# A change to a kernel

A Trainium2 kernel in Tile. Each change is traced through the code before it is run; then its result is given, and at the end why.

## The inputs

The reference program's inputs, by name, type and shape:

~~~text
L0_attn_x: float32 [16, 256, 128]
L0_attn_Wq: float32 [128, 128]
L0_attn_bq: float32 [128]
L0_attn_Wl: float32 [128, 32]
L0_attn_bl: float32 [32]
L0_attn_Wk: float32 [32, 128]
L0_attn_bk: float32 [128]
L0_attn_Wv: float32 [32, 128]
L0_attn_bv: float32 [128]
L0_attn_Wo: float32 [128, 128]
L0_attn_bo: float32 [128]
L0_ffn_Wqkv: float32 [6, 128, 3072]
L0_ffn_q_scale: float32 [6, 64]
L0_ffn_k_scale: float32 [6, 64]
L0_ffn_Wo: float32 [6, 1024, 128]
L0_ffn_ln_g: float32 [6, 128]
L0_ffn_ln_b: float32 [6, 128]
L0_ffn_W1: float32 [6, 128, 682]
L0_ffn_b1: float32 [6, 682]
L0_ffn_W2: float32 [6, 341, 128]
L0_ffn_b2: float32 [6, 128]
L1_attn_in_proj_w: float32 [644, 128]
L1_attn_conv_w: float32 [384, 4]
L1_attn_conv_b: float32 [384]
L1_attn_init_states: float32 [4, 64, 64]
L1_attn_dt_bias: float32 [4]
L1_attn_A_log: float32 [4]
L1_attn_D: float32 [4]
L1_attn_norm_w: float32 [256]
L1_attn_out_proj_w: float32 [128, 256]
L1_ffn_wqkv: float32 [2, 128, 1536]
L1_ffn_q_scale: float32 [2, 64]
L1_ffn_k_scale: float32 [2, 64]
L1_ffn_wo: float32 [2, 512, 128]
L1_ffn_ln_g: float32 [2, 128]
L1_ffn_ln_b: float32 [2, 128]
L1_ffn_w1: float32 [2, 128, 682]
L1_ffn_b1: float32 [2, 682]
L1_ffn_w2: float32 [2, 341, 128]
L1_ffn_b2: float32 [2, 128]
~~~

## The kernel

This version passes the check below. Parts that the changes do not touch are left out, as marked.

~~~python
from contextlib import ExitStack, contextmanager
import numpy as np
import concourse.bass as bass
import concourse.tile as tile
from concourse import mybir
from concourse._compat import with_exitstack
from concourse.masks import make_identity
F32 = mybir.dt.float32
BF16 = mybir.dt.bfloat16
I32 = mybir.dt.int32
AF = mybir.ActivationFunctionType
ALU = mybir.AluOpType
AX = mybir.AxisListType
P = 128
B = 16
S = 256
T = B * S
NBLK = T // P
TT = 512
NTT = T // TT
E = 64
HID = 341
CHUNKS = [(0, 128), (128, 128), (256, 85)]
HIDDEN = -1.0e30
EPS = 1e-5
class Stack:
    def __init__(self, ctx, tc):
        self.tc, self.nc = tc, tc.nc
        nc = tc.nc
        self.const = ctx.enter_context(tc.tile_pool(name="const", bufs=1))
        self.pools, self.wides = None, None
        self.small = ctx.enter_context(tc.tile_pool(name="small", bufs=4))
        self.norm = ctx.enter_context(tc.tile_pool(name="norm", bufs=2))
        self.n = 0
        c = self.const
        self.ident = c.tile([P, P], F32, name="ident")
        make_identity(nc, self.ident)
        self.mean_w = c.tile([P, P], F32, name="mean_w")
        nc.gpsimd.memset(self.mean_w, 1.0 / P)
        self.neg_half = c.tile([P, 32], F32, name="neg_half")
        nc.gpsimd.memset(self.neg_half, -0.5)
        self.tiny = c.tile([P, 32], F32, name="tiny")
        nc.gpsimd.memset(self.tiny, 1e-24)
        self.ident_bf = c.tile([P, P], BF16, name="ident_bf")
        nc.vector.tensor_copy(self.ident_bf, self.ident)
        self.center = c.tile([P, P], F32, name="center")
# ... lines 47 to 50 left out
    def banks(self):
        with ExitStack() as stack:
            pool = lambda kind: stack.enter_context(
                self.tc.tile_pool(name=f"ps_{kind}", bufs=2, space=bass.MemoryType.PSUM)
            )
            self.pools = {kind: pool(kind) for kind in ("mm", "s", "t", "o")}
            yield
            self.pools = None
    @contextmanager
    def pairs(self):
        with self.tc.tile_pool(name="ps_wide", bufs=1, space=bass.MemoryType.PSUM) as pool:
            self.wides = pool
            yield
            self.wides = None
    @contextmanager
    def resident_x(self, load):
        with self.tc.tile_pool(name="x", bufs=1) as pool:
            self.x = pool.tile([P, T], F32, name="x")
            if load:
                for t in range(NTT):
                    self.nc.sync.dma_start(self.x[:, bass.ts(t, TT)], self.xd[:, bass.ts(t, TT)])
            yield
            for t in range(NTT):
                self.nc.sync.dma_start(self.xd[:, bass.ts(t, TT)], self.x[:, bass.ts(t, TT)])
            self.x = None
    def wide(self, kind, what):
        return self.wides.tile([P, 1024], F32, tag=f"wide_{kind}", name=self.name(what))
    def ps(self, kind):
        if self.wides is not None:
            return self.wide(kind if kind in ("t", "o") else "t", kind)[:, 0:512]
        return self.pools[kind].tile([P, 512], F32, tag=kind, name=self.name(kind))
    def add_shifted(self, what, b, t0, n):
        for rows, off in ((slice(0, 64), 0), (slice(64, P), 1)):
            c0 = self.pad + t0 + off
            ys = self.y[rows, b, c0 : c0 + n]
            self.nc.vector.tensor_add(ys, ys, what[rows])
    def name(self, what):
        self.n += 1
        return f"{what}_{self.n}"
    def evac(self, out, in_):
        self.n += 1
        if self.n % 2:
            self.nc.vector.tensor_copy(out, in_)
        else:
            self.nc.scalar.copy(out, in_)
    def rsqrt(self, out, in_):
        self.nc.gpsimd.tensor_tensor(out, in_, self.neg_half[:, : in_.shape[1]], ALU.pow)
    def token_rsqrt_of_mean(self, squares, weight, eps):
        nc = self.nc
        n = squares[0].shape[1] // P
        ps = self.ps("o")
        for b in range(n):
            for i, sq in enumerate(squares):
                nc.tensor.matmul(
                    ps[:, b : b + 1],
                    sq[:, b * P : (b + 1) * P],
                    weight,
                    start=(i == 0),
                    stop=(i == len(squares) - 1),
                )
        var = self.small.tile([P, 4], F32, tag="var", name=self.name("var"))
        nc.vector.tensor_scalar_add(var[:, :n], ps[:, :n], eps)
        rstd = self.small.tile([P, 4], F32, tag="rstd", name=self.name("rstd"))
        self.rsqrt(rstd[:, :n], var[:, :n])
        pb = self.ps("mm")
        for b in range(n):
            nc.tensor.transpose(
                pb[:, b * P : (b + 1) * P], rstd[:, b : b + 1].to_broadcast([P, P]), self.ident
            )
        return pb
    def layernorm(self, out, h):
        nc = self.nc
        pm = self.ps("mm")
        nc.tensor.matmul(pm, self.mean_w, h, start=True, stop=True)
        cen = self.norm.tile([P, TT], F32, tag="cen", name=self.name("cen"))
        nc.vector.tensor_sub(cen, h, pm)
        sq = self.norm.tile([P, TT], F32, tag="sqn", name=self.name("sqn"))
        nc.gpsimd.tensor_mul(sq, cen, cen)
        pb = self.token_rsqrt_of_mean([sq], self.mean_w[:, 0:1], EPS)
        nc.vector.tensor_mul(out, cen, pb)
    def normed(self, out):
        for t in range(NTT):
            sl = bass.ts(t, TT)
            self.layernorm(out[:, sl], self.x[:, sl])
def load_x(k, x):
    nc = k.nc
    with k.tc.tile_pool(name="xload", bufs=1) as pool:
        xt = pool.tile([P, NBLK, P], F32, name="xt")
        src = x.rearrange("b s d -> (b s) d").rearrange("(c p) d -> p c d", p=P)
        for q in range(NTT):
            nc.sync.dma_start(xt[:, 4 * q : 4 * q + 4, :], src[:, 4 * q : 4 * q + 4, :])
        for q in range(NTT):
            pt = k.ps("t")
            for j in range(4):
                nc.tensor.transpose(pt[:, j * P : (j + 1) * P], xt[:, 4 * q + j, :], k.ident)
            k.evac(k.x[:, q * TT : (q + 1) * TT], pt)
@with_exitstack
def latent_attention(ctx: ExitStack, k: Stack, w):
    nc = k.nc
    H, D, LAT = 16, 8, 32
    SCALE = D**-0.5
    wp = ctx.enter_context(k.tc.tile_pool(name="la_w", bufs=1))
    work = ctx.enter_context(k.tc.tile_pool(name="la", bufs=2))
    deep = ctx.enter_context(k.tc.tile_pool(name="la_deep", bufs=3))
    wq = wp.tile([P, 4, 4, 32], F32, name="wq")
    wk = wp.tile([LAT, 4, 4, 32], F32, name="wk")
    bq = wp.tile([P, 4], F32, name="bq")
    bk = wp.tile([P, 4], F32, name="bk")
    for t in (wq, wk, bq, bk):
        nc.gpsimd.memset(t, 0.0)
    wl = wp.tile([P, LAT], F32, name="wl")
    wv = wp.tile([LAT, P], F32, name="wv")
    wo = wp.tile([P, P], F32, name="wo")
    bl = wp.tile([LAT, 1], F32, name="bl")
    bo = wp.tile([P, 1], F32, name="bo")
    bv = wp.tile([P, P], F32, name="bv")
    nc.sync.dma_start(wl, w["Wl"])
    nc.sync.dma_start(bl, w["bl"].unsqueeze(1))
    for g in range(4):
        cols = slice(32 * g, 32 * g + 32)
        nc.sync.dma_start(wq[:, g, :, 0:D], w["Wq"][:, cols].rearrange("p (r d) -> p r d", d=D))
        nc.sync.dma_start(wk[:, g, :, 0:D], w["Wk"][:, cols].rearrange("p (r d) -> p r d", d=D))
    for r in range(4):
        for bt, name in ((bq, "bq"), (bk, "bk")):
            nc.sync.dma_start(
                bt[32 * r : 32 * r + D, :],
                w[name].rearrange("(g r d) -> r d g", r=4, d=D)[r],
            )
    nc.sync.dma_start(wv, w["Wv"])
    nc.sync.dma_start(bv, w["bv"].partition_broadcast(P))
    nc.sync.dma_start(wo, w["Wo"])
    nc.sync.dma_start(bo, w["bo"].unsqueeze(1))
    xn = wp.tile([P, T], F32, name="xn")
    k.normed(xn)
    for t in range(NTT):
        sl = bass.ts(t, TT)
        pl = k.ps("mm")
        nc.tensor.matmul(pl[0:LAT, :], wl, xn[:, sl], start=True, stop=True)
        lat = work.tile([LAT, TT], F32, tag="lat", name=k.name("lat"))
        nc.scalar.activation(lat, pl[0:LAT, :], AF.Identity, bias=bl)
        qT = work.tile([P, 4, TT], F32, tag="qT", bufs=3, name=k.name("qT"))
        kT = work.tile([P, 4, TT], F32, tag="kT", name=k.name("kT"))
        for g in range(4):
            pq = k.ps("mm")
            nc.tensor.matmul(
                pq, wq[:, g].rearrange("p r d -> p (r d)"), xn[:, sl], start=True, stop=True
            )
            nc.vector.tensor_scalar(qT[:, g, :], pq, bq[:, g : g + 1], SCALE, ALU.add, ALU.mult)
            pk = k.ps("mm")
            nc.tensor.matmul(
                pk, wk[:, g].rearrange("p r d -> p (r d)"), lat, start=True, stop=True
            )
            nc.scalar.activation(kT[:, g, :], pk, AF.Identity, bias=bk[:, g : g + 1])
        v = work.tile([P, 4, P], F32, tag="v", name=k.name("v"))
        pv = k.ps("mm")
        for c in range(4):
            nc.tensor.matmul(
                pv[:, c * P : (c + 1) * P], lat[:, c * P : (c + 1) * P], wv, start=True, stop=True
            )
        nc.vector.tensor_add(
            v, pv.rearrange("p (c d) -> p c d", d=P), bv.unsqueeze(1).to_broadcast([P, 4, P])
        )
        oT = work.tile([P, TT], F32, tag="oT", name=k.name("oT"))
        pot = k.ps("mm")
        for c in range(4):
            s0 = (c // 2) * S
            po = k.ps("o")
            sums = k.small.tile([P, H], F32, tag="sums", name=k.name("sums"))
            for r in range(4):
                rows = slice(32 * r, 32 * r + D)
                for gp in range(2):
                    heads = [8 * gp + r, 8 * gp + 4 + r]
                    pss = k.ps("s").rearrange("p (h j) -> p h j", h=2)
                    for i in range(2):
                        nc.tensor.matmul(
                            pss[:, i, :],
                            qT[rows, 2 * gp + i, c * P : (c + 1) * P],
                            kT[rows, 2 * gp + i, s0 : s0 + S],
                            start=True,
                            stop=True,
                        )
                    nmax = k.small.tile([P, 2], F32, tag="nmax", name=k.name("nmax"))
                    nc.vector.tensor_reduce(nmax, pss, AX.X, ALU.max, negate=True)
                    pr = deep.tile([P, 2, S], F32, tag="pr", name=k.name("pr"))
                    for i, h in enumerate(heads):
                        nc.scalar.activation(
                            pr[:, i, :],
                            pss[:, i, :],
                            AF.Exp,
                            bias=nmax[:, i : i + 1],
                            accum_out=sums[:, h : h + 1],
                        )
                    pt = k.ps("t").rearrange("p (h j i) -> p h j i", h=2, j=2)
                    for i in range(2):
                        for j in range(2):
                            nc.tensor.transpose(
                                pt[:, i, j, :], pr[:, i, j * P : (j + 1) * P], k.ident
                            )
                    prT = deep.tile([P, 2, 2, P], F32, tag="prT", name=k.name("prT"))
                    k.evac(prT, pt)
                    for i, h in enumerate(heads):
                        for j in range(2):
                            nc.tensor.matmul(
                                po[:, h * D : (h + 1) * D],
                                prT[:, i, j, :],
                                v[:, (c // 2) * 2 + j, h * D : (h + 1) * D],
                                start=(j == 0),
                                stop=(j == 1),
                            )
            rs = k.small.tile([P, H], F32, tag="rs", name=k.name("rs"))
            nc.vector.reciprocal(rs, sums)
            o = work.tile([P, H, D], F32, tag="o", name=k.name("o"))
            nc.vector.tensor_mul(
                o,
                po[:, 0:P].rearrange("p (h d) -> p h d", d=D),
                rs.unsqueeze(2).to_broadcast([P, H, D]),
            )
            nc.tensor.transpose(
                pot[:, c * P : (c + 1) * P], o.rearrange("p h d -> p (h d)"), k.ident
            )
        k.evac(oT, pot)
        px = k.ps("mm")
        nc.tensor.matmul(px, wo, oT, start=True, stop=True)
        nc.vector.scalar_tensor_tensor(k.x[:, sl], px, bo, k.x[:, sl], ALU.add, ALU.add)
def window_mask(nc, once, W):
    raw = once.tile([P, 2, 2 * W], F32, name="mask_f32")
    nc.gpsimd.memset(raw, 0.0)
    for c in range(P // W):
        rows = raw[c * W : (c + 1) * W]
        for base, mult, step in ((0, -1, 1), (W, 1, -1)):
            nc.gpsimd.affine_select(
                out=rows,
                in_=rows,
                compare_op=ALU.is_ge,
                fill=HIDDEN,
                base=base,
                pattern=[[0, 2], [step, 2 * W]],
                channel_multiplier=mult,
            )
    nc.gpsimd.memset(raw[0:W, 0, 0:W], HIDDEN)
    mask = once.tile([P, 2, 2 * W], BF16, name="mask")
    nc.vector.tensor_copy(mask, raw)
    return mask
def rsqrt_of(k, n2, n):
    nc = k.nc
    x = k.small.tile([P, 32], F32, tag="rx", name=k.name("rx"))[:, 0:n]
    y = k.small.tile([P, 32], F32, tag="ry", name=k.name("ry"))[:, 0:n]
    t = k.small.tile([P, 32], F32, tag="rt", name=k.name("rt"))[:, 0:n]
    nc.vector.tensor_max(x, n2, k.tiny[:, 0:n])
    nc.vector.tensor_scalar(y.bitcast(I32), x.bitcast(I32), 1, None, ALU.logical_shift_right)
    nc.vector.tensor_scalar(
        y.bitcast(I32), y.bitcast(I32), -1.0, float(0x5F3759DF), ALU.mult, ALU.add
    )
    for _ in range(3):
        nc.gpsimd.tensor_mul(t, y, y)
        nc.gpsimd.tensor_mul(t, t, x)
        nc.gpsimd.tensor_scalar(t, t, -0.5, 1.5, ALU.mult, ALU.add)
        nc.gpsimd.tensor_mul(y, y, t)
    return y
class Attention:
    def __init__(self, k, pools, H, W, wqkv, wo, tab, mask, values):
        self.k, self.H, self.W = k, H, W
        self.work, self.deep = pools
        self.wqkv, self.wo, self.tab, self.mask = wqkv, wo, tab, mask
        self.NP = H // 2
        self.KS = 2 * W
        self.NC = P // W
        self.vt, self.vc = values
        self.rots, self.kT, self.qT, self.v, self.pr, self.prT, self.o, self.oT = (
            {} for _ in range(8)
        )
    def run(self):
        stages = (
            (0, self.scores),
            (2, self.project),
            (2, self.values),
            (0, self.weights),
            (1, self.transposes),
            (0, self.apply),
            (0, self.output),
        )
        for i in range(-2, NBLK):
            for ahead, stage in stages:
                if 0 <= i + ahead < NBLK:
                    stage(i + ahead)
    def project(self, n):
        k, nc, H, NP = self.k, self.k.nc, self.H, self.NP
        b, blk = divmod(n, 2)
        HE = H * E
        half = E // 2
        c0 = self.W + blk * P
        lhs = k.y[:, b, c0 : c0 + P]
        n2 = k.small.tile([P, 2, H], F32, tag="n2", name=k.name("n2"))
        rots = []
        for which in range(2):
            pq = k.wide("q", "pq")
            for c in range(HE // 512):
                col = which * HE + c * 512
                nc.tensor.matmul(
                    pq[:, c * 512 : (c + 1) * 512],
                    lhs,
                    self.wqkv[:, col : col + 512],
                    start=True,
                    stop=True,
                )
            pq = pq[:, 0:HE]
            sq = self.deep.tile([P, H, E], F32, tag="sq", name=k.name("sq"))
            nc.scalar.activation(sq.rearrange("p h e -> p (h e)"), pq, AF.Square)
            rot = self.work.tile([P, H, E], F32, tag=f"rot{which}", name=k.name("rot"))
            t2 = self.deep.tile([P, H, 2, half], F32, tag="t2", name=k.name("t2"))
            cos = self.tab[:, 2 * which, blk, :].unsqueeze(1)
            sin = self.tab[:, 2 * which + 1, blk, :].rearrange("p (i e) -> p i e", i=2)
            nc.vector.tensor_mul(
# ... lines 364 to 381 left out
    def transposes(self, n):
        k, nc, NP = self.k, self.k.nc, self.NP
        b, blk = divmod(n, 2)
        if blk == 0:
            self.kT[b] = self.work.tile([P, NP, S], F32, tag="kT", name=k.name("kT"))
        kT = self.kT[b]
        qT = self.qT[n] = self.work.tile([P, NP, P], F32, tag="qT", name=k.name("qT"))
        rots = self.rots.pop(n)
        for rot, dst in ((rots[0], qT), (rots[1], kT[:, :, blk * P : (blk + 1) * P])):
# ... lines 391 to 395 left out
    def values(self, n):
        k, nc, H, W = self.k, self.k.nc, self.H, self.W
        b, blk = divmod(n, 2)
        HE = H * E
        t0 = W + blk * P
        vt, vc = self.vt[n % 3], self.vc[n % 3]
        pv = k.wide("o", "pv")
        wv = self.wqkv[:, 2 * HE : 3 * HE]
# ... lines 404 to 407 left out
        G = wv.shape[1]
# ... lines 409 to 430 left out
    def scores(self, n):
        k, nc, W, NP, KS = self.k, self.k.nc, self.W, self.NP, self.KS
        b, blk = divmod(n, 2)
        qT, kT = self.qT.pop(n), self.kT[b]
        ps = k.wide("s", "s")
# ... lines 436 to 458 left out
        nm = k.small.tile([P, 2, NP], F32, tag="nm", name=k.name("nm"))
        nc.vector.tensor_reduce(nm, sc, AX.X, ALU.max, negate=True)
        pr = self.pr[n] = self.deep.tile([P, NP, 2, KS], F32, tag="pr", name=k.name("pr"))
# ... lines 462 to 466 left out
        pr = pr.rearrange("p c i j -> p (c i j)")
        nc.scalar.activation(pr, pr, AF.Exp)
    def weights(self, n):
        k, nc = self.k, self.k.nc
        pr = self.pr.pop(n).rearrange("p c i j -> p (c i j)")
        pt = k.wide("t", "pt").rearrange("p (g i) -> p g i", i=P)
        for g in range(8):
            nc.tensor.transpose(pt[:, g, :], pr[:, g * P : (g + 1) * P], k.ident)
        prT = self.prT[n] = self.deep.tile([P, 8, P], F32, tag="prT", name=k.name("prT"))
        nc.scalar.copy(prT, pt)
    def apply(self, n):
        k, nc, W, NP = self.k, self.k.nc, self.W, self.NP
        prT, v = self.prT.pop(n), self.v.pop(n)
        o = self.o[n] = self.deep.tile([P, NP, 2, E], F32, tag="o", name=k.name("o"))
        for c0 in range(0, NP, 4):
            po = k.wide("o", "po").rearrange("p (i n) -> p i n", i=2)[:, :, 0 : 4 * (E + 1)]
            po = po.rearrange("p i (c e) -> p i c e", e=E + 1)
            for c in range(4):
                for ch in range(self.NC):
                    for par in range(2):
                        if W == 64:
                            rows, g = slice(0, P), 2 * (c0 + c) + par
                        else:
                            rows, g = slice(64 * par, 64 * par + 64), c0 + c
                        nc.tensor.matmul(
                            po[ch * W : (ch + 1) * W, par, c, :],
                            prT[rows, g, ch * W : (ch + 1) * W],
                            v[rows, ch, g, :],
                            start=True,
                            stop=True,
                        )
            rs = k.small.tile([P, 2, 4], F32, tag="rs", name=k.name("rs"))
            nc.vector.reciprocal(rs, po[:, :, :, E])
            nc.vector.tensor_mul(
                o[:, c0 : c0 + 4].rearrange("p c i e -> p i c e"),
                po[:, :, :, 0:E],
                rs.unsqueeze(3).to_broadcast([P, 2, 4, E]),
            )
    def output(self, n):
        k, nc, NP = self.k, self.k.nc, self.NP
        b, blk = divmod(n, 2)
        if blk == 0:
            self.oT[b] = self.work.tile([P, NP, S], F32, tag="oT", bufs=1, name=k.name("oT"))
        oT, o = self.oT[b], self.o.pop(n)
        pt = k.wide("t", "pt")[:, 0 : NP * P].rearrange("p (c t) -> p c t", t=P)
# ... lines 512 to 516 left out
        py = k.wide("o", "py")[:, 0:S]
# ... lines 518 to 522 left out
def ffn_norm(k, deep, t):
    nc = k.nc
    h = k.y[:, 2 * t : 2 * t + 2, k.pad : k.pad + S]
    ps = k.wide("ts"[t % 2], "pm")
    pm, pv = ps[:, 0:TT], ps[:, TT : TT + 4]
    nc.tensor.matmul(pm.rearrange("p (n s) -> p n s", s=S), k.center, h, start=True, stop=True)
    sq = k.norm.tile([P, TT], F32, tag="sqn", name=k.name("sqn"))
    nc.scalar.activation(sq, pm, AF.Square)
    cen = k.norm.tile([P, TT], F32, tag="cen", name=k.name("cen"))
# ... lines 532 to 536 left out
    var = k.small.tile([P, 4], F32, tag="var", name=k.name("var"))
    nc.vector.tensor_scalar_add(var, pv, EPS)
    rstd = k.small.tile([P, 4], F32, tag="rstd", name=k.name("rstd"))
# ... lines 540 to 545 left out
    xn = deep.tile([P, TT], F32, tag="xn", name=k.name("xn"))
    nc.vector.tensor_mul(xn, cen, pb)
    return xn
def feed_forward(k, pools, w1, w2, b1, b2, t, xn):
    nc = k.nc
    work, deep = pools
    ga = work.tile([P, 3, TT], F32, tag="ga", bufs=1, name=k.name("ga"))
    for c, (c0, n) in enumerate(CHUNKS):
# ... lines 554 to 558 left out
        gl = deep.tile([P, TT], F32, tag="gl", name=k.name("gl"))
# ... lines 560 to 563 left out
    py = k.wide("o", "py")[:, 0:TT]
    for c, (_, n) in enumerate(CHUNKS):
        nc.tensor.matmul(py, w2[0:n, c, :], ga[0:n, c, :], start=(c == 0), stop=(c == 2))
    for rows, off in ((slice(0, 64), 0), (slice(64, P), 1)):
        c0 = k.pad + off
# ... lines 569 to 573 left out
def local_transformer(ctx: ExitStack, k: Stack, w, H, W, rope, depth, out=None):
    nc = k.nc
    NP = H // 2
    once = ctx.enter_context(k.tc.tile_pool(name=f"lt{W}_once", bufs=1))
    wp = ctx.enter_context(k.tc.tile_pool(name=f"lt{W}_w", bufs=2))
    work = ctx.enter_context(k.tc.tile_pool(name=f"lt{W}_work", bufs=2))
    deep = ctx.enter_context(k.tc.tile_pool(name=f"lt{W}_deep", bufs=2))
    pools = (work, deep)
    k.pad = W
    k.y = once.tile([P, B, W + S + 1], F32, name="y")
    nc.gpsimd.memset(k.y[:, :, 0 : W + 1], 0.0)
    mask = window_mask(nc, once, W)
    rt = once.tile([P, 4, 2, E], F32, name="rt")
    for i in range(4):
        nc.sync.dma_start(rt[:, i], rope[i].rearrange("(c p) e -> p c e", p=P))
    cols = {}
    for name in ("ln_g", "ln_b", "b2"):
        cols[name] = once.tile([P, depth], F32, name=f"c_{name}")
        nc.sync.dma_start(cols[name], w[name].rearrange("l p -> p l"))
    b1 = once.tile([P, depth, 6], F32, name="b1")
    for i in range(6):
        c0, n = CHUNKS[i % 3]
# ... lines 596 to 598 left out
    vt = [once.tile([P, groups, 8, E + 1], F32, name=f"vt{i}") for i in range(3)]
    vc = [once.tile([P, P // W, 8, E + 1], F32, name=f"vc{i}") for i in range(3)]
# ... lines 601 to 603 left out
    for t in range(NTT):
        xn = deep.tile([P, TT], F32, tag="xn", name=k.name("xn"))
        xt = deep.tile([P, TT], F32, tag="xt", name=k.name("xt"))
        nc.sync.dma_start(xt, k.xd[:, bass.ts(t, TT)])
        k.layernorm(xn, xt)
        for rows, off in ((slice(0, 64), 0), (slice(64, P), 1)):
# ... lines 610 to 613 left out
    for l in range(depth):
        wqkv = wp.tile([P, 3 * H * E], F32, tag="wqkv", bufs=1, name=k.name("wqkv"))
# ... lines 616 to 618 left out
        sc = wp.tile([P, 4, E], F32, tag="sc", name=k.name("sc"))
# ... lines 620 to 625 left out
        wo = wp.tile([P, NP, P], F32, tag="wo", bufs=1, name=k.name("wo"))
        nc.sync.dma_start(wo, w["wo"][l].rearrange("(c p) d -> p c d", p=P))
        w1 = wp.tile([P, 2 * HID], F32, tag="w1", name=k.name("w1"))
        nc.sync.dma_start(w1, w["w1"][l])
        w2 = wp.tile([P, 3, P], F32, tag="w2", name=k.name("w2"))
        for c, (c0, n) in enumerate(CHUNKS):
            nc.sync.dma_start(w2[0:n, c, :], w["w2"][l, c0 : c0 + n, :])
        nc.vector.tensor_scalar_mul(sc[:, 0:2], sc[:, 0:2], 8.0)
        tab = wp.tile([P, 4, 2, E], F32, tag="tab", name=k.name("tab"))
        nc.vector.tensor_mul(tab, rt, sc.unsqueeze(2).to_broadcast([P, 4, 2, E]))
        pb = k.wide("o", "pb")[:, 0:6]
        bl = wp.tile([P, 6], F32, tag="bl", name=k.name("bl"))
# ... lines 638 to 656 left out
    for t in range(NTT):
        xt = deep.tile([P, TT], F32, tag="xt", name=k.name("xt"))
        nc.sync.dma_start(xt, k.xd[:, bass.ts(t, TT)])
        for rows, off in ((slice(0, 64), 0), (slice(64, P), 1)):
# ... lines 661 to 665 left out
        pt = k.wide("t", "pt")[:, 0:TT]
        for j in range(4):
            nc.tensor.transpose(pt[:, j * P : (j + 1) * P], xt[:, j * P : (j + 1) * P], k.ident)
        ot = deep.tile([P, 4, P], F32, tag="xn", name=k.name("ot"))
        k.evac(ot.rearrange("p c d -> p (c d)"), pt)
        dst = out.rearrange("b s d -> (b s) d").rearrange("(c p) d -> p c d", p=P)
        nc.sync.dma_start(dst[:, 4 * t : 4 * t + 4, :], ot)
@with_exitstack
def mamba(ctx: ExitStack, k: Stack, w):
    nc = k.nc
    H, DI, NC = 4, 256, 3
    TAPS = 4
    once = ctx.enter_context(k.tc.tile_pool(name="mb_once", bufs=1))
    work = ctx.enter_context(k.tc.tile_pool(name="mb_work", bufs=2))
    deep = ctx.enter_context(k.tc.tile_pool(name="mb_deep", bufs=3))
    tri = once.tile([P, 3, P], F32, name="tri")
# ... lines 682 to 693 left out
    gt = once.tile([P, P], F32, name="gt")
# ... lines 695 to 698 left out
    mean_w = once.tile([P, 1], F32, name="mb_mean_w")
# ... lines 700 to 702 left out
    win = once.tile([P, n_full + 1, P], F32, name="win")
# ... lines 704 to 707 left out
    wout = once.tile([P, DI], F32, name="wout")
    nc.sync.dma_start(wout, w["out_proj_w"])
    cw = once.tile([P, NC, TAPS], F32, name="cw")
    nc.sync.dma_start(cw, w["conv_w"].rearrange("(c p) k -> p c k", p=P))
    cb = once.tile([P, NC], F32, name="cb")
    nc.sync.dma_start(cb, w["conv_b"].rearrange("(c p) -> p c", p=P))
    nw = once.tile([P, 2], F32, name="nw")
    nc.sync.dma_start(nw, w["norm_w"].rearrange("(c p) -> p c", p=P))
    dcol = once.tile([P, 2], F32, name="dcol")
    init = once.tile([P, 2, P], F32, name="init")
    nc.gpsimd.memset(init, 0.0)
    for h in range(H):
        rows = slice(64 * (h % 2), 64 * (h % 2) + 64)
        nc.sync.dma_start(dcol[rows, h // 2 : h // 2 + 1], w["D"][h : h + 1].partition_broadcast(64))
        nc.sync.dma_start(init[rows, h // 2, rows], w["init_states"][h])
    dt_bias = once.tile([P, H], F32, name="dt_bias")
    nc.sync.dma_start(dt_bias, w["dt_bias"].partition_broadcast(P))
    a_neg = once.tile([P, H], F32, name="a_neg")
# ... lines 726 to 728 left out
    winT = once.tile([P, n_in], F32, name="winT")
    for c in range(n_full + 1):
        n = P if c < n_full else H
        pt = k.ps("t")
        nc.tensor.transpose(pt[:, 0:n], win[0:n, c, :], k.ident[0:n, 0:n])
        k.evac(winT[:, c * P : c * P + n], pt[:, 0:n])
    woutT = once.tile([P, 2, P], F32, name="woutT")
    initT = once.tile([P, 2, P], F32, name="initT")
    for src, dst in ((wout.rearrange("p (c d) -> p c d", d=P), woutT), (init, initT)):
        pt = k.ps("t")
# ... lines 739 to 741 left out
    xn = once.tile([P, T], F32, name="xn")
    k.normed(xn)
    sz = once.tile([P, 2, T], F32, name="sz")
    xc = once.tile([P, 2, T], F32, name="xc")
    bT = once.tile([E, T], F32, name="bT")
    cT = once.tile([P, T], F32, name="cT")
    dt = once.tile([P, NBLK, H], F32, name="dt")
    for t in range(NTT):
        sl = bass.ts(t, TT)
        for c in range(2):
            pz = k.ps("mm")
            nc.tensor.matmul(pz, winT[:, c * P : (c + 1) * P], xn[:, sl], start=True, stop=True)
            nc.scalar.activation(sz[:, c, sl], pz, AF.Silu)
        for c in range(NC):
# ... lines 756 to 759 left out
            acc = deep.tile([P, 2, S], F32, tag="acc", name=k.name("acc"))
# ... lines 761 to 791 left out
    u, z, z2, s = (once.tile([P, n], F32, name=f"sp_{i}") for i in "uzqs")
# ... lines 793 to 805 left out
    a = once.tile([P, NBLK, H], F32, name="a")
    nc.vector.tensor_mul(a, dt, a_neg.unsqueeze(1).to_broadcast([P, NBLK, H]))
    for b in range(B):
        sl = slice(b * S, (b + 1) * S)
# ... lines 810 to 813 left out
        cbm = work.tile([P, 3 * P], F32, tag="cbm", name=k.name("cbm"))
        nc.vector.tensor_mul(cbm, tri, pc[:, 0 : 3 * P])
        xdt = work.tile([P, 2, H, E], F32, tag="xdt", name=k.name("xdt"))
        for i in range(2):
            pt = k.ps("t")
            for c in range(2):
                nc.tensor.transpose(pt[:, c * P : (c + 1) * P], xc[:, c, toks[i]], k.ident)
            nc.vector.tensor_mul(
                xdt[:, i],
                pt[:, 0:DI].rearrange("p (h e) -> p h e", e=E),
                dt[:, 2 * b + i, :].unsqueeze(2).to_broadcast([P, H, E]),
            )
        y2 = work.tile([P, 2, S], F32, tag="y2", name=k.name("y2"))
        sqs = []
        for c in range(2):
            pcs = k.ps("mm")[:, 0:S]
            sums = []
            for i in range(2):
                ab = deep.tile([P, 2, E], F32, tag=f"ab{i}", name=k.name("ab"))
                nc.gpsimd.tensor_copy(
                    ab, a[:, 2 * b + i, 2 * c : 2 * c + 2].unsqueeze(2).to_broadcast([P, 2, E])
                )
                sums.append(ab.rearrange("p h e -> p (h e)"))
            nc.tensor.matmul(pcs, sums[0], tri[:, 0:S], start=True, stop=False)
            nc.tensor.matmul(pcs[:, P:S], sums[1], tri[:, 0:P], start=False, stop=True)
            ce = work.tile([P, S], F32, tag="ce", name=k.name("ce"))
            nc.scalar.activation(ce, pcs, AF.Exp)
            nc.gpsimd.tensor_mul(ce, ce, cT[:, sl])
            py = k.ps("o")[:, 0:S]
            nc.tensor.matmul(py, initT[:, c, :], ce, start=True, stop=False)
            for i in range(2):
                h = 2 * c + i
                a0, a1 = (a[:, 2 * b + j, h : h + 1] for j in range(2))
                w0 = deep.tile([P, P], F32, tag="w0", name=k.name("w0"))
                w1 = deep.tile([P, P], F32, tag="w1", name=k.name("w1"))
                nc.vector.tensor_scalar_mul(w0, gt, a0)
                nc.vector.tensor_scalar_mul(w1, gt, a1)
                pseg = k.ps("s")
                nc.tensor.matmul(pseg[:, 0:S], w0, tri[:, 0:S], start=True, stop=False)
                nc.tensor.matmul(
                    pseg[:, P:S], a1.to_broadcast([P, P]), tri[:, 0:P], start=False, stop=True
                )
                nc.tensor.matmul(pseg[:, S : 3 * P], w1, tri[:, 0:P], start=True, stop=True)
                g = deep.tile([P, 3 * P], F32, tag="g", name=k.name("g"))
                nc.scalar.activation(g, pseg[:, 0 : 3 * P], AF.Exp)
                nc.gpsimd.tensor_mul(g, g, cbm)
                rows = slice(64 * i, 64 * i + 64)
                nc.tensor.matmul(py[rows, :], xdt[:, 0, h, :], g[:, 0:S], start=False, stop=False)
                nc.tensor.matmul(
                    py[rows, P:S], xdt[:, 1, h, :], g[:, S : 3 * P], start=False, stop=True
                )
            nc.vector.scalar_tensor_tensor(
                y2[:, c, :], xc[:, c, sl], dcol[:, c : c + 1], py, ALU.mult, ALU.add
            )
            nc.vector.tensor_mul(y2[:, c, :], y2[:, c, :], sz[:, c, sl])
            sq = deep.tile([P, S], F32, tag="sq", name=k.name("sq"))
            nc.gpsimd.tensor_mul(sq, y2[:, c, :], y2[:, c, :])
            sqs.append(sq)
        pb = k.token_rsqrt_of_mean(sqs, mean_w, EPS)
        po = k.ps("mm")[:, 0:S]
        for c in range(2):
            nc.vector.scalar_tensor_tensor(
                y2[:, c, :], y2[:, c, :], nw[:, c : c + 1], pb[:, 0:S], ALU.mult, ALU.mult
            )
            nc.tensor.matmul(po, woutT[:, c, :], y2[:, c, :], start=(c == 0), stop=(c == 1))
        nc.vector.tensor_add(k.x[:, sl], k.x[:, sl], po)
def rotary(window):
    half = np.arange(0, E, 2, dtype=np.float32)
    inv_freq = (1.0 / np.float32(10000.0) ** (half / np.float32(E))).astype(np.float32)
    pos = np.arange(S, dtype=np.float32)
    freqs = pos[:, None] * inv_freq[None, :]
    freqs = np.concatenate([freqs, freqs], -1).astype(np.float64)
    base = (half.astype(np.float64) + 0.4 * E) / (1.4 * E)
    scale = base[None, :] ** ((pos.astype(np.float64) - S // 2) / (window // 2))[:, None]
    scale = np.concatenate([scale, scale], -1)
    sign = np.where(np.arange(E) < E // 2, -1.0, 1.0)
    cos, sin = np.cos(freqs), np.sin(freqs) * sign
    return np.stack([cos * scale, sin * scale, cos / scale, sin / scale]).astype(np.float32)
@with_exitstack
def tile_kernel(ctx: ExitStack, tc: tile.TileContext, a, out):
    k = Stack(ctx, tc)
    part = lambda prefix, **names: {
        n: a[prefix + names.get(n, n)]
        for n in ("wqkv", "q_scale", "k_scale", "wo", "ln_g", "ln_b", "w1", "b1", "w2", "b2")
    }
    every = lambda prefix: {n[len(prefix) :]: v for n, v in a.items() if n.startswith(prefix)}
    upper = part("L0_ffn_", wqkv="Wqkv", wo="Wo", w1="W1", w2="W2")
    with k.banks(), k.resident_x(False):
        load_x(k, a["L0_attn_x"])
        latent_attention(k, every("L0_attn_"))
    with k.pairs():
        local_transformer(k, upper, 16, 32, a["rope32"], 6)
    with k.banks(), k.resident_x(True):
        mamba(k, every("L1_attn_"))
    with k.pairs():
        local_transformer(k, part("L1_ffn_"), 8, 64, a["rope64"], 2, out)
def kernel(**inputs):
    import concourse.bacc as bacc
    from concourse.bass_utils import run_bass_kernel_spmd
    nc = bacc.Bacc("TRN2", target_bir_lowering=False, num_devices=1)
    arrays, aps = {}, {}
    given = dict(inputs, rope32=rotary(32), rope64=rotary(64))
    for name, value in given.items():
        value = np.ascontiguousarray(value)
        arrays[f"in_{name}"] = value
        aps[name] = nc.dram_tensor(
            f"in_{name}", value.shape, mybir.dt.from_np(value.dtype), kind="ExternalInput"
        ).ap()
    out = nc.dram_tensor("out", (B, S, P), F32, kind="ExternalOutput").ap()
    with tile.TileContext(nc) as tc:
        tile_kernel(tc, aps, out)
    return run_bass_kernel_spmd(nc, [arrays], core_ids=[0]).results[0]["out"]
~~~

## The check

Each version is built for the chip and then run in the instruction-level simulator with its race detector on. The run must end, and the outputs must be finite and agree with the reference within bounds. A version can fail by a data race, a semaphore race, a deadlock, NaN or inf, wrong values, a read of memory that it has not written, or a refusal by the build. The simulator fills memory that was never written with NaN and refuses most reads of bytes that still belong to an earlier tile. Tile gives a tile its slot at its first write; tiles of one tag take their slots in the order in which the code first writes them, while other ready work may be reordered; a deadlock over slots is found when the kernel is built. The race detector takes semaphore waits and drains, with what follows from them, as order. Queue order serves between TensorE's matmuls and transposes, except in the row-tile case below; on another engine it does not order a compute instruction's write after an earlier compute instruction's read, whatever the distance. It also counts as data races, when nothing orders them, two engines on one PSUM bank and 32-partition quadrant, reads included; two matmuls from different row tiles of one tiling mode into one bank and quadrant; and two Pool instructions in which different Q7 cores both read or both write the same 16 partitions, the cores being counted from each operand's start partition. A wait on an engine's compute instruction covers its earlier compute instructions. Most reads of SBUF or PSUM bytes last written under another tensor's name are refused, padding included.

## Change 1, to the kernel above

~~~diff
--- before.py
+++ after.py
@@ -132,146 +132,225 @@
         for t in range(NTT):
             sl = bass.ts(t, TT)
             self.layernorm(out[:, sl], self.x[:, sl])
-def load_x(k, x):
-    nc = k.nc
-    with k.tc.tile_pool(name="xload", bufs=1) as pool:
-        xt = pool.tile([P, NBLK, P], F32, name="xt")
-        src = x.rearrange("b s d -> (b s) d").rearrange("(c p) d -> p c d", p=P)
-        for q in range(NTT):
-            nc.sync.dma_start(xt[:, 4 * q : 4 * q + 4, :], src[:, 4 * q : 4 * q + 4, :])
-        for q in range(NTT):
-            pt = k.ps("t")
-            for j in range(4):
-                nc.tensor.transpose(pt[:, j * P : (j + 1) * P], xt[:, 4 * q + j, :], k.ident)
-            k.evac(k.x[:, q * TT : (q + 1) * TT], pt)
 @with_exitstack
-def latent_attention(ctx: ExitStack, k: Stack, w):
+def latent_attention(ctx: ExitStack, k: Stack, w, x_in):
     nc = k.nc
     H, D, LAT = 16, 8, 32
     SCALE = D**-0.5
     wp = ctx.enter_context(k.tc.tile_pool(name="la_w", bufs=1))
     work = ctx.enter_context(k.tc.tile_pool(name="la", bufs=2))
-    deep = ctx.enter_context(k.tc.tile_pool(name="la_deep", bufs=3))
-    wq = wp.tile([P, 4, 4, 32], F32, name="wq")
-    wk = wp.tile([LAT, 4, 4, 32], F32, name="wk")
-    bq = wp.tile([P, 4], F32, name="bq")
-    bk = wp.tile([P, 4], F32, name="bk")
-    for t in (wq, wk, bq, bk):
-        nc.gpsimd.memset(t, 0.0)
+    psum = lambda name, bufs: ctx.enter_context(
+        k.tc.tile_pool(name=name, bufs=bufs, space=bass.MemoryType.PSUM)
+    )
+    ps_s, ps_st, ps_o, ps_m = psum("la_s", 2), psum("la_st", 2), psum("la_o", 1), psum("la_m", 1)
+    bank = lambda: ps_m.tile([P, 512], F32, tag="m", name=k.name("m"))
+    wq = wp.tile([P, P], F32, name="wq")
+    wk = wp.tile([LAT, P], F32, name="wk")
     wl = wp.tile([P, LAT], F32, name="wl")
     wv = wp.tile([LAT, P], F32, name="wv")
     wo = wp.tile([P, P], F32, name="wo")
+    bq, bk, bo = (wp.tile([P, 1], F32, name=n) for n in ("bq", "bk", "bo"))
     bl = wp.tile([LAT, 1], F32, name="bl")
-    bo = wp.tile([P, 1], F32, name="bo")
     bv = wp.tile([P, P], F32, name="bv")
-    nc.sync.dma_start(wl, w["Wl"])
-    nc.sync.dma_start(bl, w["bl"].unsqueeze(1))
-    for g in range(4):
-        cols = slice(32 * g, 32 * g + 32)
-        nc.sync.dma_start(wq[:, g, :, 0:D], w["Wq"][:, cols].rearrange("p (r d) -> p r d", d=D))
-        nc.sync.dma_start(wk[:, g, :, 0:D], w["Wk"][:, cols].rearrange("p (r d) -> p r d", d=D))
-    for r in range(4):
-        for bt, name in ((bq, "bq"), (bk, "bk")):
-            nc.sync.dma_start(
-                bt[32 * r : 32 * r + D, :],
-                w[name].rearrange("(g r d) -> r d g", r=4, d=D)[r],
-            )
-    nc.sync.dma_start(wv, w["Wv"])
-    nc.sync.dma_start(bv, w["bv"].partition_broadcast(P))
-    nc.sync.dma_start(wo, w["Wo"])
-    nc.sync.dma_start(bo, w["bo"].unsqueeze(1))
-    xn = wp.tile([P, T], F32, name="xn")
-    k.normed(xn)
-    for t in range(NTT):
+    for t, name in ((wl, "Wl"), (wq, "Wq"), (wk, "Wk"), (wv, "Wv"), (wo, "Wo")):
+        nc.scalar.dma_start(t, w[name])
+    for t, name in ((bl, "bl"), (bq, "bq"), (bk, "bk"), (bo, "bo")):
+        nc.scalar.dma_start(t, w[name].unsqueeze(1))
+    nc.scalar.dma_start(bv, w["bv"].partition_broadcast(P))
+    qa = [wp.tile([P, 4, TT], F32, name=f"qa{i}") for i in range(3)]
+    ka = [wp.tile([P, 4, TT], F32, name=f"ka{i}") for i in range(3)]
+    va = [wp.tile([P, 4, H, 32], F32, name=f"va{i}") for i in range(3)]
+    for i in range(3):
+        nc.vector.memset(qa[i], 0.0)
+        nc.vector.memset(ka[i], 0.0)
+        nc.gpsimd.memset(va[i][:, :, :, 2 * D :], 0.0)
+        nc.gpsimd.memset(va[i][:, :, :, D : 2 * D], 1.0)
+    row = wp.tile([4, 2, TT], F32, name="row")
+    nc.gpsimd.memset(row[:, 0], 0.0)
+    nc.gpsimd.memset(row[:, 1], 1.0)
+    for i in range(3):
+        nc.sync.dma_start(ka[i][D::32], row[:, 1:2].to_broadcast([4, 4, TT]))
+    xt = wp.tile([P, NBLK, P], F32, name="xt")
+    src = x_in.rearrange("b s d -> (b s) d").rearrange("(c p) d -> p c d", p=P)
+    for q in range(NTT):
+        nc.sync.dma_start(xt[:, 4 * q : 4 * q + 4, :], src[:, 4 * q : 4 * q + 4, :])
+    def rows_of(r, g):
+        return slice(32 * r + g * D, 32 * r + (g + 1) * D)
+    def prepare(t):
         sl = bass.ts(t, TT)
-        pl = k.ps("mm")
-        nc.tensor.matmul(pl[0:LAT, :], wl, xn[:, sl], start=True, stop=True)
-        lat = work.tile([LAT, TT], F32, tag="lat", name=k.name("lat"))
-        nc.scalar.activation(lat, pl[0:LAT, :], AF.Identity, bias=bl)
-        qT = work.tile([P, 4, TT], F32, tag="qT", bufs=3, name=k.name("qT"))
-        kT = work.tile([P, 4, TT], F32, tag="kT", name=k.name("kT"))
-        for g in range(4):
-            pq = k.ps("mm")
-            nc.tensor.matmul(
-                pq, wq[:, g].rearrange("p r d -> p (r d)"), xn[:, sl], start=True, stop=True
-            )
-            nc.vector.tensor_scalar(qT[:, g, :], pq, bq[:, g : g + 1], SCALE, ALU.add, ALU.mult)
-            pk = k.ps("mm")
-            nc.tensor.matmul(
-                pk, wk[:, g].rearrange("p r d -> p (r d)"), lat, start=True, stop=True
-            )
-            nc.scalar.activation(kT[:, g, :], pk, AF.Identity, bias=bk[:, g : g + 1])
-        v = work.tile([P, 4, P], F32, tag="v", name=k.name("v"))
-        pv = k.ps("mm")
+        ps = bank()
+        for j in range(4):
+            nc.tensor.transpose(ps[:, j * P : (j + 1) * P], xt[:, 4 * t + j, :], k.ident)
+        nc.scalar.copy(k.x[:, sl], ps)
+        yield
+        ps = bank()
+        nc.tensor.matmul(ps, k.center, k.x[:, sl], start=True, stop=True)
+        sq = k.norm.tile([P, TT], F32, tag="sqn", name=k.name("sqn"))
+        nc.scalar.activation(sq, ps, AF.Square)
+        cen = k.norm.tile([P, TT], F32, tag="cen", name=k.name("cen"))
+        nc.scalar.copy(cen, ps)
+        yield
+        ps = bank()
         for c in range(4):
             nc.tensor.matmul(
-                pv[:, c * P : (c + 1) * P], lat[:, c * P : (c + 1) * P], wv, start=True, stop=True
-            )
+                ps[:, c : c + 1], sq[:, bass.ts(c, P)], k.mean_w[:, 0:1], start=True, stop=True
+            )
+        var = k.small.tile([P, 4], F32, tag="var", name=k.name("var"))
+        nc.vector.tensor_scalar_add(var, ps[:, 0:4], EPS)
+        rstd = k.small.tile([P, 4], F32, tag="rstd", name=k.name("rstd"))
+        k.rsqrt(rstd, var)
+        yield
+        ps = bank()
+        for c in range(4):
+            nc.tensor.transpose(
+                ps[:, bass.ts(c, P)], rstd[:, c : c + 1].to_broadcast([P, P]), k.ident
+            )
+        xn = work.tile([P, TT], F32, tag="xn", name=k.name("xn"))
+        nc.vector.tensor_mul(xn, cen, ps)
+        yield
+        ps = bank()
+        nc.tensor.matmul(ps[0:LAT], wl, xn, start=True, stop=True)
+        lat = work.tile([LAT, TT], F32, tag="lat", name=k.name("lat"))
+        nc.scalar.activation(lat, ps[0:LAT], AF.Identity, bias=bl)
+        yield
+        q, kk = (work.tile([P, TT], F32, tag=i, name=k.name(i)) for i in "qk")
+        ps = bank()
+        nc.tensor.matmul(ps, wq, xn, start=True, stop=True)
+        nc.vector.tensor_scalar(q, ps, bq, SCALE, ALU.add, ALU.mult)
+        queues = (nc.sync, nc.gpsimd) if t == 0 else (nc.sync, nc.sync)
+        def spread(src, dst):
+            for r in range(4):
+                for g in range(4):
+                    queues[g % 2].dma_start(dst[32 * r : 32 * r + D, g], src[rows_of(r, g)])
+        nc.sync.dma_start(qa[t % 3][D::32], row[:, 0:1].to_broadcast([4, 4, TT]))
+        spread(q, qa[t % 3])
+        yield
+        ps = bank()
+        nc.tensor.matmul(ps, wk, lat, start=True, stop=True)
+        nc.scalar.activation(kk, ps, AF.Identity, bias=bk)
+        spread(kk, ka[t % 3])
+        yield
+        ps = bank()
+        for c in range(4):
+            nc.tensor.matmul(ps[:, bass.ts(c, P)], lat[:, bass.ts(c, P)], wv, start=True, stop=True)
         nc.vector.tensor_add(
-            v, pv.rearrange("p (c d) -> p c d", d=P), bv.unsqueeze(1).to_broadcast([P, 4, P])
-        )
-        oT = work.tile([P, TT], F32, tag="oT", name=k.name("oT"))
-        pot = k.ps("mm")
-        for c in range(4):
-            s0 = (c // 2) * S
-            po = k.ps("o")
-            sums = k.small.tile([P, H], F32, tag="sums", name=k.name("sums"))
+            va[t % 3][:, :, :, 0:D],
+            ps.rearrange("p (c h d) -> p c h d", c=4, d=D),
+            bv.rearrange("p (h d) -> p h d", d=D).unsqueeze(1).to_broadcast([P, 4, H, D]),
+        )
+    nms, oss, weights, outs = {}, {}, {}, {}
+    def maximum(m):
+        b, i = divmod(m, 8)
+        blk, g = divmod(i, 4)
+        t, c0 = b // 2, (b % 2) * S
+        q, key = qa[t % 3], ka[t % 3]
+        cols = slice(c0 + blk * P, c0 + (blk + 1) * P)
+        if g == 0:
+            nms[b, blk] = k.small.tile([P, 4, 4], F32, tag="nm", name=k.name("nm"))
+        nm = nms[b, blk]
+        for rp in range(2):
+            ps = ps_s.tile([P, 512], F32, tag="s", name=k.name("s"))
+            ps = ps.rearrange("p (r j) -> p r j", r=2)
+            for r in range(2):
+                rows = slice(32 * (2 * rp + r), 32 * (2 * rp + r) + 32)
+                nc.tensor.matmul(
+                    ps[:, r, :], q[rows, g, cols], key[rows, g, c0 : c0 + S], start=True, stop=True
+                )
+            nc.vector.tensor_reduce(
+                nm[:, g, 2 * rp : 2 * rp + 2], ps, AX.X, ALU.max, negate=True
+            )
+    def subtract(m):
+        b, i = divmod(m, 8)
+        blk, g = divmod(i, 4)
+        if g != 3:
+            return
+        t, c0 = b // 2, (b % 2) * S
+        nm = nms.pop((b, blk))
+        ps = bank()
+        for g in range(4):
+            nc.tensor.transpose(ps[0:4, bass.ts(g, P)], nm[:, g, :], k.ident)
+        nmT = work.tile([4, 4, P], F32, tag="nmT", name=k.name("nmT"))
+        nc.scalar.copy(nmT.rearrange("r g t -> r (g t)"), ps[0:4])
+        nc.scalar.dma_start(qa[t % 3][D::32, :, c0 + blk * P : c0 + (blk + 1) * P], nmT)
+    def weigh(m):
+        b, i = divmod(m, 8)
+        g, rp = divmod(i, 2)
+        t, c0 = b // 2, (b % 2) * S
+        ps = ps_st.tile([P, 1024], F32, tag="st", name=k.name("st"))
+        st = ps.rearrange("p (r j i) -> p r j i", r=2, j=2)
+        for j in range(2):
+            for r in range(2):
+                rows = slice(32 * (2 * rp + r), 32 * (2 * rp + r) + 32)
+                nc.tensor.matmul(
+                    st[:, r, j, :],
+                    ka[t % 3][rows, g, c0 + j * P : c0 + (j + 1) * P],
+                    qa[t % 3][rows, g, c0 : c0 + S],
+                    start=True,
+                    stop=True,
+                )
+        pT = work.tile([P, 2, 2, S], F32, tag="pT", bufs=4, name=k.name("pT"))
+        nc.scalar.activation(pT.rearrange("p r j i -> p (r j i)"), ps, AF.Exp)
+        weights[m] = pT
+    def apply(m):
+        b, i = divmod(m, 8)
+        g, rp = divmod(i, 2)
+        t, c0 = b // 2, (b % 2) * S
+        if rp == 0:
+            return
+        pTs = weights.pop(m - 1), weights.pop(m)
+        po = ps_o.tile([P, 512], F32, tag="o", name=k.name("o"))
+        for j in range(2):
             for r in range(4):
-                rows = slice(32 * r, 32 * r + D)
-                for gp in range(2):
-                    heads = [8 * gp + r, 8 * gp + 4 + r]
-                    pss = k.ps("s").rearrange("p (h j) -> p h j", h=2)
-                    for i in range(2):
-                        nc.tensor.matmul(
-                            pss[:, i, :],
-                            qT[rows, 2 * gp + i, c * P : (c + 1) * P],
-                            kT[rows, 2 * gp + i, s0 : s0 + S],
-                            start=True,
-                            stop=True,
-                        )
-                    nmax = k.small.tile([P, 2], F32, tag="nmax", name=k.name("nmax"))
-                    nc.vector.tensor_reduce(nmax, pss, AX.X, ALU.max, negate=True)
-                    pr = deep.tile([P, 2, S], F32, tag="pr", name=k.name("pr"))
-                    for i, h in enumerate(heads):
-                        nc.scalar.activation(
-                            pr[:, i, :],
-                            pss[:, i, :],
-                            AF.Exp,
-                            bias=nmax[:, i : i + 1],
-                            accum_out=sums[:, h : h + 1],
-                        )
-                    pt = k.ps("t").rearrange("p (h j i) -> p h j i", h=2, j=2)
-                    for i in range(2):
-                        for j in range(2):
-                            nc.tensor.transpose(
-                                pt[:, i, j, :], pr[:, i, j * P : (j + 1) * P], k.ident
-                            )
-                    prT = deep.tile([P, 2, 2, P], F32, tag="prT", name=k.name("prT"))
-                    k.evac(prT, pt)
-                    for i, h in enumerate(heads):
-                        for j in range(2):
-                            nc.tensor.matmul(
-                                po[:, h * D : (h + 1) * D],
-                                prT[:, i, j, :],
-                                v[:, (c // 2) * 2 + j, h * D : (h + 1) * D],
-                                start=(j == 0),
-                                stop=(j == 1),
-                            )
-            rs = k.small.tile([P, H], F32, tag="rs", name=k.name("rs"))
-            nc.vector.reciprocal(rs, sums)
-            o = work.tile([P, H, D], F32, tag="o", name=k.name("o"))
-            nc.vector.tensor_mul(
-                o,
-                po[:, 0:P].rearrange("p (h d) -> p h d", d=D),
-                rs.unsqueeze(2).to_broadcast([P, H, D]),
-            )
-            nc.tensor.transpose(
-                pot[:, c * P : (c + 1) * P], o.rearrange("p h d -> p (h d)"), k.ident
-            )
-        k.evac(oT, pot)
-        px = k.ps("mm")
-        nc.tensor.matmul(px, wo, oT, start=True, stop=True)
+                nc.tensor.matmul(
+                    po[32 * r : 32 * r + 32, 0:S],
+                    va[t % 3][:, 2 * (b % 2) + j, 4 * g + r, :],
+                    pTs[r // 2][:, r % 2, j, :],
+                    start=(j == 0),
+                    stop=(j == 1),
+                )
+        if i == 1 and b % 2 == 0:
+            oss[t] = work.tile([P, 4, TT], F32, tag="os", name=k.name("os"))
+        nc.scalar.copy(oss[t][:, g, c0 : c0 + S], po[:, 0:S])
+    def gather(t):
+        os = oss.pop(t)
+        o = work.tile([P, TT], F32, tag="of", name=k.name("of"))
+        sums = work.tile([P, TT], F32, tag="sums", name=k.name("sums"))
+        for dst, first in ((sums, D), (o, 0)):
+            for r in range(4):
+                rows = slice(32 * r + first, 32 * r + first + D)
+                for g in range(4):
+                    queue = nc.sync if g == 3 or (t == NTT - 1 and g == 2) else nc.gpsimd
+                    queue.dma_start(dst[rows_of(r, g)], os[rows, g])
+        outs[t] = o, sums
+    def finish(t):
+        sl = bass.ts(t, TT)
+        o, sums = outs.pop(t)
+        nc.vector.reciprocal(sums, sums)
+        nc.vector.tensor_mul(o, o, sums)
+        px = bank()
+        nc.tensor.matmul(px, wo, o, start=True, stop=True)
         nc.vector.scalar_tensor_tensor(k.x[:, sl], px, bo, k.x[:, sl], ALU.add, ALU.add)
+    for _ in prepare(0):
+        pass
+    AHEAD = 12
+    for m in range(-AHEAD, 8 * B + 2):
+        at = m + AHEAD
+        if at == 0 or (at % 16 == 12 and at // 16 + 2 < NTT):
+            steps = prepare(1 if at == 0 else at // 16 + 2)
+        if 0 <= m < 8 * B:
+            weigh(m)
+        if at < 8 * B:
+            maximum(at)
+        next(steps, None)
+        if 1 <= at <= 8 * B:
+            subtract(at - 1)
+        if 1 <= m <= 8 * B:
+            apply(m - 1)
+        if m % 16 == 1 and m > 16:
+            gather(m // 16 - 1)
+        if m % 16 == 15 and m > 16:
+            finish(m // 16 - 1)
+    finish(NTT - 1)
 def window_mask(nc, once, W):
     raw = once.tile([P, 2, 2 * W], F32, name="mask_f32")
     nc.gpsimd.memset(raw, 0.0)
@@ -898,9 +977,8 @@
     }
     every = lambda prefix: {n[len(prefix) :]: v for n, v in a.items() if n.startswith(prefix)}
     upper = part("L0_ffn_", wqkv="Wqkv", wo="Wo", w1="W1", w2="W2")
-    with k.banks(), k.resident_x(False):
-        load_x(k, a["L0_attn_x"])
-        latent_attention(k, every("L0_attn_"))
+    with k.resident_x(False):
+        latent_attention(k, every("L0_attn_"), a["L0_attn_x"])
     with k.pairs():
         local_transformer(k, upper, 16, 32, a["rope32"], 6)
     with k.banks(), k.resident_x(True):
@@ -913,6 +991,10 @@
     nc = bacc.Bacc("TRN2", target_bir_lowering=False, num_devices=1)
     arrays, aps = {}, {}
     given = dict(inputs, rope32=rotary(32), rope64=rotary(64))
+    order = np.arange(P).reshape(4, 4, 8).transpose(1, 0, 2).ravel()
+    for name, axis in (("Wq", 1), ("bq", 0), ("Wk", 1), ("bk", 0), ("Wo", 0)):
+        name = f"L0_attn_{name}"
+        given[name] = np.take(np.asarray(given[name]), order, axis)
     for name, value in given.items():
         value = np.ascontiguousarray(value)
         arrays[f"in_{name}"] = value
~~~

### Trace

1. The diff, hunk by hunk.
- Hunk 1, set-up: `load_x` is removed. PSUM pools `la_s` (2), `la_st` (2 of [P, 1024]), `la_o` (1) and `la_m` (1) are new. Tiles `qa`, `ka`, `va` (three each), `row` and `xt` are new, and weights load on the scalar queue.
- Hunk 1, `prepare(t)`: transpose, norm, lat, q, k and v through tag `m`, with `spread` DMAs into `qa` and `ka`.
- Hunk 1, `maximum`, `subtract`, `weigh`, `apply`, `gather`, `finish`: tags `s`, `m`, `st`, `o`, `nm`, `nmT`, `pT`, `os`, `of`, `sums`. A loop over m = -12..129 drives them.
- Hunk 2: `k.banks()` is dropped around the first phase.
- Hunk 3: the host permutes Wq, bq, Wk, bk and Wo by `order`.

2. Does the space fit? PSUM: `s` 2×1, `st` 2×2, `o` 1 and `m` 1 give 8 of 8 banks. The new function calls no `k.ps`, so the missing `k.banks()` is not touched.
SBUF in KiB per partition: x 16, qa and ka 48, va 24, xt 16, row 4, weights about 3. The work pool holds xn 4, lat 4, q and k 8, nmT 4, pT 16, os 16, of and sums 8, together 60. Norm takes 8, const and small about 5. The sum is about 184 against roughly 208 usable, so it fits.

3. Is every byte written before its first read?
- `qa[i]` and `ka[i]` are memset whole.
- `va` columns 8:16 and 16:32 are memset, and columns 0:8 come from `tensor_add` in `prepare`.
- `row[:, 0]` and `row[:, 1]` are both memset.
- `os[:, g, c0:c0+S]` is written on 128 partitions for g = 0..3 and both b of a tile. The last write is `apply(16t+15)` at m = 16t+16, and `gather(t)` follows at m = 16t+17.
- `of` and `sums` receive rows 32r+8g..+8 for all r and g, which covers 128 partitions.
- The lines that fill `k.center` in `__init__` are left out.
No unwritten read appears in the printed lines.

4. Do the indices agree? `order[32r+8g+d] = 32g+8r+d`, so row 32r+8g+d of `q` holds head 4g+r. `spread` moves `src[rows_of(r, g)]` to `dst[32*r : 32*r+D, g]`. `apply` pairs quadrant r of group g with `va[..., 4*g+r, :]`, the same head, and Wv is unpermuted. `gather` returns the result to `rows_of(r, g)`, which matches the permuted rows of Wo. Row 32r+8 holds 1 in `ka` and minus the maximum in `qa`, so `weigh` forms score minus maximum. The ones in `va` columns 8:16 place the sums in rows 32r+8..32r+15, which `gather` reads with `first = D`. The arithmetic is consistent.

5. Does the pipeline run in a valid order? `prepare` has seven yields and needs eight `next` calls.
- `prepare(1)` runs at at = 0..7, `prepare(2)` at 12..19 and `prepare(7)` at 92..99. `maximum` first needs tile t at at = 16t.
- `prepare(3)` rewrites `qa[0]` at at = 33. The last `weigh` of tile 0 is m = 15, at = 27. It rewrites `va[0]` at at = 35, and the last `apply` of tile 0 is m = 16, at = 28.
- `subtract(8b+7)` is issued at at = 8b+8, and `weigh(8b)` at at = 8b+12. `subtract(3)` writes columns 0:128 of row 8, while `maximum(4..7)` reads columns 128:256, which are still zero.
- `gather(7)` falls on m = 129, the last trip. `finish(6)` falls on m = 127 and `finish(7)` follows the loop.
Every producer precedes its consumer.

6. Can slots deadlock? Each `m` tile is read out in the same step that writes it. At most three `pT` tiles of 4 are live: m-2, m-1 and m on even m. `os(t+1)` is first written at m = 16t+18, after `gather(t)` at 16t+17. `of` and `sums` of tile t are consumed at m = 16t+31, before `gather(t+1)` at 16t+33. At most two `nm` tiles of 4 are live. No cycle forms.

7. Are the new operands legal? Matmul operands start at partitions 0, 32, 64 and 96, and every output has at most 512 columns inside one bank. GpSimd touches only SBUF. `tensor_mul(xn, cen, ps)` and `scalar_tensor_tensor(..., px, ...)` each take one PSUM input. The DMAs on `ka[i][D::32]` and `qa[..][D::32]` step 32 partitions in dim 0 only, and the broadcast lies on the source side. Whether the builder accepts a stepped dim 0 on a DMA, the Trainium skill does not say. This leaves a small chance of a refusal, with no printed rule against it.

8. Row tiles in `maximum`. The removed code wrote both halves of `pss` with one `rows = slice(32*r, 32*r+D)`, so one row tile owned each bank. The new lines are:
`ps = ps_s.tile([P, 512], F32, tag="s", ...)`, `ps.rearrange("p (r j) -> p r j", r=2)`, `rows = slice(32*(2*rp+r), 32*(2*rp+r)+32)`, `nc.tensor.matmul(ps[:, r, :], q[rows, g, cols], key[rows, g, c0:c0+S], ...)`.
- First trip: m = -12, `maximum(0)`, rp = 0. With r = 0 the operands are partitions 0:32, K = 32, M = 128, and the output is bytes 0..1023 of the bank on all four quadrants. With r = 1 the operands are partitions 32:64 and the output is bytes 1024..2047 of the same 2 KiB bank.
- With rp = 1 the row tiles are 64 and 96, in the other bank, with the same pattern. The last call, `maximum(127)`, repeats it.
Does anything order the two matmuls? They are neighbours on TensorE and write disjoint bytes of one tile. The only reader, `tensor_reduce(nm[...], ps, ...)`, comes after both. A wait on the `spread` DMAs ahead of the second matmul does not follow from the first matmul's completion. The Trainium skill, "PSUM — Partial Sum Buffer", states that different row tiles cannot access one bank at the same time, that software must synchronise them, and that such writes raise the collision error. The check withholds queue order across row tiles and counts this pair as a data race. The pair occurs on every schedule.

9. The other tiled matmuls.
- `weigh`: `st[:, r, j, :]` starts at column 512r+256j, so r = 0 writes the first bank and r = 1 the second. Each row tile keeps its own bank. A slot is reused only after the `Exp` has read it.
- `apply`: K = 128, with column tiles `po[32r:32r+32]`. Four `start=True` groups are open in one bank, but in different quadrants, so none clears another's bits.
- `m`: the K = 32 matmuls on `lat` all start at partition 0. ScalarE alone reads the centred bank twice.
- GpSimd: the `va` memsets start at partition 0, so each core writes its own partitions.
These places hold no fault.

10. Weighing. Space, initialisation, indices, schedule and slots close in steps 2 to 6. The stepped-partition DMA of step 7 is a possible refusal that no printed line establishes. The fault of step 8 is certain and is met at the first trip of the loop, in `maximum(0)`: row tiles 0 and 32 write one bank of tag `s` with no wait between them. The forecast is that the build succeeds and the race detector reports a PSUM bank conflict.

Verdict before the run: it fails with a data race (chance of passing: 5 in 100).

### Result

The version failed with a data race.

~~~text
PsumBankConflict: PSUM bank conflict (core 0): PE WRITE(s_18_240) and the earlier PE WRITE(s_18_240) both use PSUM bank 0, partitions 0-31, and nothing orders them: the earlier instruction is PE instruction #35 and engine PE is only synchronized with PE instructions through #33. PSUM collision: two Tensor Engine matmuls from different row tiles (stationary operands at SBUF partitions 0 and 32, tiling mode 32x128) write the same PSUM bank quadrant (partitions 0-127 and 0-127) without ordering. The PE array runs different row tiles of one tiling mode concurrently; on trn2 this is NRT error 1004 (PSUM_COLLISION) at 4 or more fp32 columns per matmul and silently wrong sums at 1-2 columns.
Prior Instruction I-241 :  PE Matmult wait:S[DMAHW2_49]>=48 out=[dt.float32@s_18_240_set:[[512, 128], [1, 256]]] in=[dt.float32@ka0_127_set:[[2048, 32], [1, 256]], dt.float32@qa0_124_set:[[2048, 32], [1, 128]]] start_tensor_calc=True stop_tensor_calc=True tile_size=(32, 128) tile_position=(0, 0)  update:S[PE_49]++1
Current Instruction I-242 :  PE Matmult wait:S[DMAHW0_49]>=80 out=[dt.float32@s_18_240_set+256:[[512, 128], [1, 256]]] in=[dt.float32@ka0_127_set+65536:[[2048, 32], [1, 256]], dt.float32@qa0_124_set+65536:[[2048, 32], [1, 128]]] start_tensor_calc=True stop_tensor_calc=True tile_size=(32, 128) tile_position=(32, 0)  update:S[PE_49]++1
~~~

## Trying a fix

Step 8 found this fault. The message's pair is its r = 0 and r = 1 matmuls of `maximum(0)`: I-241 and I-242, row tiles 0 and 32, both in bank 0 of s_18_240. A repair can give each bank one row tile, within eight banks.

~~~diff
--- before.py
+++ after.py
@@ -249,14 +249,20 @@
             nms[b, blk] = k.small.tile([P, 4, 4], F32, tag="nm", name=k.name("nm"))
         nm = nms[b, blk]
-        for rp in range(2):
+        half = g % 2
+        g0 = g - half
+        for r in range(2 * half, 2 * half + 2):
+            rows = slice(32 * r, 32 * r + 32)
             ps = ps_s.tile([P, 512], F32, tag="s", name=k.name("s"))
-            ps = ps.rearrange("p (r j) -> p r j", r=2)
-            for r in range(2):
-                rows = slice(32 * (2 * rp + r), 32 * (2 * rp + r) + 32)
+            ps = ps.rearrange("p (e j) -> p e j", e=2)
+            for e in range(2):
                 nc.tensor.matmul(
-                    ps[:, r, :], q[rows, g, cols], key[rows, g, c0 : c0 + S], start=True, stop=True
+                    ps[:, e, :],
+                    q[rows, g0 + e, cols],
+                    key[rows, g0 + e, c0 : c0 + S],
+                    start=True,
+                    stop=True,
                 )
             nc.vector.tensor_reduce(
-                nm[:, g, 2 * rp : 2 * rp + 2], ps, AX.X, ALU.max, negate=True
+                nm[:, g0 : g0 + 2, r], ps, AX.X, ALU.max, negate=True
             )
     def subtract(m):
~~~

Each `s` tile now holds two groups of one row tile, and a slot passes to another row tile only after `tensor_reduce` has read it. PSUM stays at eight banks. Calls g = 0..3 still fill all sixteen columns of `nm` before `subtract`. The new risk is the strided output `nm[:, g0 : g0 + 2, r]`. Because the run stopped at an early matmul, a later fault may have been hidden; that is the larger risk, but a pass is likelier. Chance of passing: 83 in 100.

The patched version passed the check.

The run confirms that one row tile per `s` bank removes the conflict, and that the strided `nm` output is accepted and gives values within the bounds; the patched version was not run on a chip. The patch cures the fault. The change keeps its four row tiles and all its other parts. What it gives up is the alternation: the two matmuls of one tile are now neighbours in one row tile. The printed code shows no other place to mend.

## Why change 1 failed

Matmuls from different row tiles of one tiling mode must not write one PSUM bank and quadrant unless a wait or an explicit drain orders them. The rule stands in the check and in the Trainium skill, "PSUM — Partial Sum Buffer", which reports error 1004 from 4 fp32 columns per matmul. These write 256, so a chip would be harmed too (not run).

The old kernel also packed two scores into one bank, `pss[:, i, :]`, but both used one `rows = slice(32 * r, 32 * r + D)`, so queue order served.

The trace in hindsight. Step 8 decided it: it saw both the shared `s` bank and that a DMA wait ahead of the second matmul does not order it after the first. Step 3 marked the filling of `k.center` as left out, and step 2's figure for const was an estimate over left-out lines. The doubt of step 7 is settled: the build accepted the DMAs on `[D::32]`, since the run reached the simulator. The patched version alters only `maximum`, and its pass agrees with what steps 3 to 6 and 9 found.

To carry over. When a change packs several matmuls that use only part of the array's rows into one PSUM tile, list the start partition of the operands and the bank of the output for each. Within one tiling mode, outputs that share a bank and quadrant must come from one row tile, or be ordered by a wait or an explicit drain.
